# A change to a kernel

A Trainium2 kernel in Tile for eight cores. Each change is traced through the code before it is run; then its result is given, and at the end why.

## The inputs

From the reference program:

~~~python
kernel_name = 'mk_flamingo_gated_d1_seqx_r4_268c7f'
~~~

The reference program's inputs, by name, type and shape, before any split over the cores:

~~~text
x: bfloat16 [32, 128, 512]
ctx_2048: bfloat16 [32, 128, 512]
g_xattn: bfloat16 [1]
g_ffn: bfloat16 [1]
L0_xattn_q_w: bfloat16 [512, 512]
L0_xattn_q_b: bfloat16 [512]
L0_xattn_k_w: bfloat16 [512, 512]
L0_xattn_k_b: bfloat16 [512]
L0_xattn_v_w: bfloat16 [512, 512]
L0_xattn_v_b: bfloat16 [512]
L0_xattn_k_img_w: bfloat16 [512, 512]
L0_xattn_k_img_b: bfloat16 [512]
L0_xattn_v_img_w: bfloat16 [512, 512]
L0_xattn_v_img_b: bfloat16 [512]
L0_xattn_o_w: bfloat16 [512, 512]
L0_xattn_o_b: bfloat16 [512]
L0_xattn_norm_q_w: bfloat16 [512]
L0_xattn_norm_k_w: bfloat16 [512]
L0_xattn_norm_k_img_w: bfloat16 [512]
L0_ffn_gate_w: bfloat16 [512, 8]
L0_ffn_up_w: bfloat16 [512, 2048]
L0_ffn_down_w: bfloat16 [2048, 512]
L0_ffn_expert_weight: bfloat16 [512, 512]
L0_ffn_ln_gamma: bfloat16 [512]
L0_ffn_ln_beta: bfloat16 [512]
~~~

## The kernel

This version passes the check below. Lines that stand in the diff are not repeated here, as marked.

~~~python
import concourse.bass as bass
import concourse.tile as tile
from concourse import mybir
from concourse.libnrt import (
    PhysicalAddress,
    get_dma_mask_from_physical,
    logical_to_physical_core_id,
)
from concourse.masks import make_identity
BF = mybir.dt.bfloat16
F32 = mybir.dt.float32
# ... lines 12 to 17 stand in the diff
KC = 4
INTER = 2048
NI = INTER // P
def input_shard_spec():
    c8 = ("core_a", "core_b", "hbm")
    return {"x": (c8, None, None), "ctx_2048": (c8, None, None)}
def kernel(tc: tile.TileContext, ins: dict, outs: list) -> None:
    nc = tc.nc
    out = outs[0]
# ... lines 27 to 37 stand in the diff
        ctx_s = wk.tile([P, NB, D], BF, name="ctx_s", tag="raw", bufs=4)
        x_s = cst.tile([P, NB, D], BF, name="x_s")
        wk_s = wk.tile([P, KC, D], BF, name="wk_s", tag="raw", bufs=4)
        wq_s = wk.tile([P, KC, D], BF, name="wq_s", tag="raw", bufs=4)
        wv_s = wk.tile([P, KC, D], BF, name="wv_s", tag="raw", bufs=4)
        wo_s = wk.tile([P, KC, D], BF, name="wo_s", tag="raw", bufs=4)
        we_s = cst.tile([P, KC, D], BF, name="we_s")
        up_s = cst.tile([P, KC, INTER], BF, name="up_s")
        dn_s = cst.tile([P, NI, D], BF, name="dn_s")
        gw_s = cst.tile([P, KC, 8], BF, name="gw_s")
        vec = cst.tile([20, P], BF, name="vec")
        bo_row = cst.tile([1, D], BF, name="bo_row")
        gam_b = cst.tile([P, D], BF, name="gam_b")
        bet_b = cst.tile([P, D], BF, name="bet_b")
# ... lines 52 to 77 stand in the diff
        sp.dma_start(out=gw_s[:], in_=wview(ins["L0_ffn_gate_w"]))
        sp.dma_start(out=we_s[:], in_=wview(ins["L0_ffn_expert_weight"]))
        dnv = wview(ins["L0_ffn_down_w"])
        for h in range(2):
            sp.dma_start(out=dn_s[:, 8 * h : 8 * h + 8], in_=dnv[:, 8 * h : 8 * h + 8])
        onesms = cst.tile([P, P], BF, name="onesms")
        dve.memset(onesms[:], 1.0 / D)
        ones32 = cst.tile([P, 32], BF, name="ones32")
        dve.memset(ones32[:], 1.0)
        ones_row = cst.tile([1, P], BF, name="ones_row")
        dve.memset(ones_row[:], 1.0)
        eps5 = cst.tile([P, 1], F32, name="eps5")
        dve.memset(eps5[:], 1e-5)
        eps6 = cst.tile([P, 1], F32, name="eps6")
# ... lines 92 to 146 stand in the diff
        def rsqrt(o, i, eps, tag):
# ... lines 148 to 330 stand in the diff
                )
# ... lines 332 to 343 stand in the diff
                    tgt = PhysicalAddress.from_phys(phys[0])
                    if rank == 0:
                        if b == 0:
                            cc.wait_entry_barrier(synchronizes=[])
                        inc = sum(bin(get_dma_mask_from_physical(phys[r], phys[0])).count("1") for r in range(1, 8))
                        cc.wait_inc(cc.sems[b], inc, acquire=[recv[:, b]])
                        sp.dma_start(out=outv[:, b, 0, :], in_=fin[:, b, :])
                        sp.dma_start(out=outv[:, b, 1:8, :], in_=recv[:, b])
                    else:
                        mask = get_dma_mask_from_physical(phys[rank], phys[0])
                        cc.remote_dma(
                            recv[:, b, rank - 1, :], fin[:, b, :], remote_sem=cc.sems[b],
                            dma_engine_mask=mask, pid=tgt.pnc, routing_id=tgt.rid,
                        )
~~~

## The check

Each version is built for the chip and then run in the instruction-level simulator with its race detector on. The run must end, and the outputs must be finite and agree with the reference within bounds. A version can fail by a data race, a semaphore race, a deadlock, NaN or inf, wrong values, a read of memory that it has not written, or a refusal by the build. The simulator fills memory that was never written with NaN and refuses most reads of bytes that still belong to an earlier tile. Tile gives a tile its slot at its first write; tiles of one tag take their slots in the order in which the code first writes them, while other ready work may be reordered; a deadlock over slots is found when the kernel is built. The race detector takes semaphore waits and drains, with what follows from them, as order. Queue order serves between TensorE's matmuls and transposes, except in the row-tile case below; on another engine it does not order a compute instruction's write after an earlier compute instruction's read, whatever the distance. It also counts as data races, when nothing orders them, two engines on one PSUM bank and 32-partition quadrant, reads included; two matmuls from different row tiles of one tiling mode into one bank and quadrant; and two Pool instructions in which different Q7 cores both read or both write the same 16 partitions, the cores being counted from each operand's start partition. A wait on an engine's compute instruction covers its earlier compute instructions. Most reads of SBUF or PSUM bytes last written under another tensor's name are refused, padding included.

## Change 1, to the kernel above

~~~diff
--- before.py
+++ after.py
@@ -12,6 +12,7 @@
 ACT = mybir.ActivationFunctionType
 ALU = mybir.AluOpType
 AX = mybir.AxisListType
+ENG = mybir.EngineType
 P = 128
 D = 512
 NB = 4
@@ -27,11 +28,13 @@
     pe, act, dve, pool, sp = nc.tensor, nc.scalar, nc.vector, nc.gpsimd, nc.sync
     with tc.tile_pool(name="const", bufs=1) as cst, tc.tile_pool(
         name="work", bufs=2
-    ) as wk, tc.tile_pool(name="psum", bufs=2, space=bass.MemoryType.PSUM) as pp:
-        def ps(name, tag="m"):
+    ) as wk, tc.tile_pool(name="psum", bufs=1, space=bass.MemoryType.PSUM) as pp:
+        def ps(name, tag):
             return pp.tile([P, 512], F32, tag=tag, name=name)
-        def psb(name, tag="t"):
+        def psb(name, tag):
             return pp.tile([P, 1024], BF, tag=tag, name=name)
+        def ps2(name, tag):
+            return pp.tile([P, 2, 512], F32, tag=tag, name=name)
         act.preload_act_table_set("natural_log_exp_and_others")
         ident = cst.tile([P, P], BF, name="ident")
         make_identity(nc, ident[:])
@@ -52,26 +55,33 @@
         g_b = cst.tile([P, 2], BF, name="g_b")
         def wview(w):
             return w[:, :].rearrange("(k p) c -> p k c", p=P)
-        xv = ins["x"][:, :, :].rearrange("b p c -> p b c")
-        cxv = ins["ctx_2048"][:, :, :].rearrange("b p c -> p b c")
-        sp.dma_start(out=ctx_s[:, 0:2], in_=cxv[:, 0:2])
-        act.dma_start(out=wk_s[:, 0:2], in_=wview(ins["L0_xattn_k_img_w"])[:, 0:2])
-        sp.dma_start(out=ctx_s[:, 2:4], in_=cxv[:, 2:4])
-        act.dma_start(out=wk_s[:, 2:4], in_=wview(ins["L0_xattn_k_img_w"])[:, 2:4])
-        for i, n in enumerate(["q_b", "k_img_b", "norm_q_w", "norm_k_img_w", "v_img_b"]):
-            (sp, act)[i % 2].dma_start(
+        def ldvec(q, i, n):
+            q.dma_start(
                 out=vec[4 * i : 4 * i + 4, :],
                 in_=ins["L0_xattn_" + n][:].rearrange("(k p) -> k p", p=P),
             )
-        sp.dma_start(out=x_s[:], in_=xv)
-        act.dma_start(out=wq_s[:], in_=wview(ins["L0_xattn_q_w"]))
-        pool.dma_start(out=g_b[:, 0:1], in_=ins["g_xattn"][:].partition_broadcast(P))
-        pool.dma_start(out=g_b[:, 1:2], in_=ins["g_ffn"][:].partition_broadcast(P))
+        xv = ins["x"][:, :, :].rearrange("b p c -> p b c")
+        cxv = ins["ctx_2048"][:, :, :].rearrange("b p c -> p b c")
+        wkv = wview(ins["L0_xattn_k_img_w"])
+        sp.dma_start(out=ctx_s[:, 0:2], in_=cxv[:, 0:2])
+        act.dma_start(out=wk_s[:, 0:2], in_=wkv[:, 0:2])
+        sp.dma_start(out=ctx_s[:, 2:4], in_=cxv[:, 2:4])
+        act.dma_start(out=wk_s[:, 2:4], in_=wkv[:, 2:4])
+        ldvec(sp, 0, "q_b")
+        ldvec(act, 1, "k_img_b")
+        ldvec(sp, 2, "norm_q_w")
+        ldvec(act, 3, "norm_k_img_w")
+        ldvec(sp, 4, "v_img_b")
+        sp.dma_start(out=x_s[:, 0:2], in_=xv[:, 0:2])
+        sp.dma_start(out=x_s[:, 2:4], in_=xv[:, 2:4])
+        sp.dma_start(out=wq_s[:], in_=wview(ins["L0_xattn_q_w"]))
+        sp.dma_start(out=g_b[:, 0:1], in_=ins["g_xattn"][:].partition_broadcast(P))
+        sp.dma_start(out=g_b[:, 1:2], in_=ins["g_ffn"][:].partition_broadcast(P))
         sp.dma_start(out=wv_s[:], in_=wview(ins["L0_xattn_v_img_w"]))
         sp.dma_start(out=bo_row[:], in_=ins["L0_xattn_o_b"][:].unsqueeze(0))
         sp.dma_start(out=wo_s[:], in_=wview(ins["L0_xattn_o_w"]))
-        pool.dma_start(out=gam_b[:], in_=ins["L0_ffn_ln_gamma"][:].partition_broadcast(P))
-        pool.dma_start(out=bet_b[:], in_=ins["L0_ffn_ln_beta"][:].partition_broadcast(P))
+        sp.dma_start(out=gam_b[:], in_=ins["L0_ffn_ln_gamma"][:].partition_broadcast(P))
+        sp.dma_start(out=bet_b[:], in_=ins["L0_ffn_ln_beta"][:].partition_broadcast(P))
         upv = ins["L0_ffn_up_w"][:, :].rearrange("(k p) i -> p k i", p=P)
         for h in range(2):
             sp.dma_start(out=up_s[:, 2 * h : 2 * h + 2], in_=upv[:, 2 * h : 2 * h + 2])
@@ -92,55 +102,38 @@
         dve.memset(eps6[:], 1e-6)
         selc = cst.tile([P, 4], F32, name="selc")
         dve.tensor_reduce(
-            out=selc[:],
-            in_=ident[:].rearrange("p (j t) -> p t j", t=32)[:, 0:4, :],
-            axis=AX.X,
-            op=ALU.add,
+            out=selc[:], in_=ident[:].rearrange("p (j t) -> p t j", t=32)[:, 0:4, :], axis=AX.X, op=ALU.add
         )
         sel = cst.tile([P, 4, P], BF, name="sel")
         for g in range(4):
             dve.tensor_copy(out=sel[:, g, :], in_=selc[:, g : g + 1].to_broadcast([P, P]))
         mneg = [cst.tile([P, 4, 32], BF, name=f"mneg{b}") for b in range(NB)]
         for b in range(NB):
-            pool.memset(mneg[b][:], 0.0)
+            dve.memset(mneg[b][:], 0.0)
         tg = cst.tile([P, 2], F32, name="tg")
         tge = cst.tile([P, 2], F32, name="tge")
-        act.activation(out=tge[:], in_=g_b[:], func=ACT.Exp, scale=2.0)
-        dve.tensor_scalar(out=tge[:], in0=tge[:], scalar1=1.0, scalar2=None, op0=ALU.add)
-        dve.reciprocal(out=tge[:], in_=tge[:])
-        dve.tensor_scalar(out=tg[:], in0=tge[:], scalar1=-2.0, scalar2=1.0, op0=ALU.mult, op1=ALU.add)
         cv = cst.tile([P, 20], F32, name="cv")
-        pvec = psb("pvec")
-        pe.transpose(out=pvec[:, 0:20], in_=vec[:], identity=ident[0:20, 0:20])
-        dve.tensor_copy(out=cv[:], in_=pvec[:, 0:20])
         bq, bk, nq, nk, bv = (cv[:, 4 * i : 4 * i + 4] for i in range(5))
         wprod = cst.tile([P, 4], F32, name="wprod")
-        dve.scalar_tensor_tensor(out=wprod[:], in0=nq, scalar=float(32 ** -0.5), in1=nk, op0=ALU.mult, op1=ALU.mult)
         wbk = cst.tile([P, 4], F32, name="wbk")
-        dve.tensor_tensor(out=wbk[:], in0=wprod[:], in1=bk, op=ALU.mult)
         bvrep = cst.tile([P, KC, P], BF, name="bvrep")
-        for k in range(KC):
-            dve.tensor_copy(out=bvrep[:, k, :], in_=bv[:, k : k + 1].to_broadcast([P, P]))
-        cp_flip = [0]
-        def evac(o, i):
-            cp_flip[0] ^= 1
-            if cp_flip[0]:
-                dve.tensor_copy(out=o, in_=i)
+        def evac(eng, o, i):
+            if eng is act:
+                act.copy(out=o, in_=i)
             else:
-                act.copy(out=o, in_=i)
-        def transpose_all(dst, src):
-            for k2 in range(2):
-                t = psb("tp")
-                for kk in range(2):
-                    for r in range(4):
-                        k = 2 * k2 + kk
-                        pe.transpose(
-                            out=t[:, kk * 512 + r * P : kk * 512 + (r + 1) * P],
-                            in_=src[:, r, k * P : (k + 1) * P],
-                            identity=ident[:],
-                        )
-                evac(dst[:, 2 * k2 : 2 * k2 + 2, :], t[:].rearrange("p (a b) -> p a b", a=2))
-        def layernorm_stats(src, mv, rstd):
+                eng.tensor_copy(out=o, in_=i)
+        def TR(dst, src, k2, tag, eng):
+            t = psb("tp", tag)
+            for kk in range(2):
+                for r in range(4):
+                    k = 2 * k2 + kk
+                    pe.transpose(
+                        out=t[:, kk * 512 + r * P : kk * 512 + (r + 1) * P],
+                        in_=src[:, r, k * P : (k + 1) * P],
+                        identity=ident[:],
+                    )
+            evac(eng, dst[:, 2 * k2 : 2 * k2 + 2, :], t[:].rearrange("p (a b) -> p a b", a=2))
+        def stats(src, mv):
             st = wk.tile([P, 6], F32, name="bnst", tag="bnst", bufs=4)
             dve.bn_stats(out=st[:], in_=src)
             dve.bn_aggr(out=mv, in_=st[:])
@@ -148,183 +141,274 @@
             t = wk.tile(list(i.shape), F32, name="lnt", tag=tag, bufs=1)
             act.activation(out=t[:], in_=i, func=ACT.Ln, bias=eps)
             act.activation(out=o, in_=t[:], func=ACT.Exp, scale=-0.5)
-        ctxT = wk.tile([P, KC, D], BF, name="ctxT", tag="T", bufs=4)
-        transpose_all(ctxT, ctx_s)
-        wkT = wk.tile([P, KC, D], BF, name="wkT", tag="T", bufs=4)
-        transpose_all(wkT, wk_s)
-        def qk_proj(wT, rhsT, bias, ev_scale, ev_bias, dstT, nm):
-            pre = wk.tile([P, 4, D], BF, name=nm + "pre", tag="qkpre", bufs=1)
-            pms = ps(nm + "ms", "st")
-            for ob in range(4):
-                pq = ps(nm + "p")
+        def wkt(name):
+            return wk.tile([P, KC, D], BF, name=name, tag="T", bufs=4)
+        ctxT, wkT, xnT, wqT = wkt("ctxT"), wkt("wkT"), wkt("xnT"), wkt("wqT")
+        kT = cst.tile([P, 4, D], BF, name="kT")
+        qT = cst.tile([P, 4, D], BF, name="qT")
+        class Proj:
+            def __init__(self, nm, wT, rhsT, bias, ev_scale, ev_bias, dstT, mstag):
+                self.nm, self.wT, self.rhsT, self.bias = nm, wT, rhsT, bias
+                self.ev_scale, self.ev_bias, self.dstT, self.mstag = ev_scale, ev_bias, dstT, mstag
+                self.pre = wk.tile([P, 4, D], BF, name=nm + "pre", tag="qkpre", bufs=2)
+                self.sq = {}
+                self.bank = {}
+            def mm(self, ob):
+                if ob % 2 == 0:
+                    self.bank[ob // 2] = ps2(self.nm + "p", ("s", "st")[ob // 2])
+                pq = self.bank[ob // 2][:, ob % 2, :]
                 for k in range(KC):
                     pe.matmul(
-                        pq[:], wT[:, k, ob * P : (ob + 1) * P], rhsT[:, k, :],
+                        pq, self.wT[:, k, ob * P : (ob + 1) * P], self.rhsT[:, k, :],
                         start=(k == 0), stop=(k == KC - 1),
                     )
-                sq = wk.tile([P, D], BF, name=nm + "sq", tag="qksq", bufs=3)
-                act.activation(out=sq[:], in_=pq[:], func=ACT.Square, bias=bias[:, ob : ob + 1])
-                if ev_scale is None:
-                    dve.tensor_scalar(
-                        out=pre[:, ob, :], in0=pq[:], scalar1=ev_bias[:, ob : ob + 1], scalar2=None, op0=ALU.add
+                sq = self.sq[ob] = wk.tile([P, D], BF, name=self.nm + "sq", tag="qksq", bufs=3)
+                act.activation(out=sq[:], in_=pq, func=ACT.Square, bias=self.bias[:, ob : ob + 1])
+                if self.ev_scale is None:
+                    act.activation(
+                        out=self.pre[:, ob, :], in_=pq, func=ACT.Identity, bias=self.ev_bias[:, ob : ob + 1]
                     )
                 else:
-                    dve.tensor_scalar(
-                        out=pre[:, ob, :], in0=pq[:], scalar1=ev_scale[:, ob : ob + 1],
-                        scalar2=ev_bias[:, ob : ob + 1], op0=ALU.mult, op1=ALU.add,
+                    act.activation(
+                        out=self.pre[:, ob, :], in_=pq, func=ACT.Identity, bias=self.ev_bias[:, ob : ob + 1],
+                        scale=self.ev_scale[:, ob : ob + 1],
                     )
-                pe.matmul(pms[:], onesms[:], sq[:], start=(ob == 0), stop=(ob == 3))
-            r = wk.tile([P, D], BF, name=nm + "r", tag="qkr")
-            rsqrt(r[:], pms[:], eps6[:], "lnqk")
+            def ms(self, ob):
+                if ob == 0:
+                    self.pms = ps(self.nm + "ms", self.mstag)
+                pe.matmul(self.pms[:], onesms[:], self.sq[ob][:], start=(ob == 0), stop=(ob == 3))
+            def fin(self):
+                self.r = wk.tile([P, D], BF, name=self.nm + "r", tag="qkr")
+                rsqrt(self.r[:], self.pms[:], eps6[:], "lnqk")
+            def mul(self, ob):
+                dve.tensor_tensor(out=self.dstT[:, ob, :], in0=self.pre[:, ob, :], in1=self.r[:], op=ALU.mult)
+        with tc.manual_schedule(engines={ENG.PE, ENG.DVE, ENG.Activation}):
+            TR(ctxT, ctx_s, 0, "t", dve)
+            TR(ctxT, ctx_s, 1, "po", act)
+            TR(wkT, wk_s, 0, "ps", dve)
+            TR(wkT, wk_s, 1, "m", act)
+            pvec = psb("pvec", "t")
+            pe.transpose(out=pvec[:, 0:20], in_=vec[:], identity=ident[0:20, 0:20])
+            dve.tensor_copy(out=cv[:], in_=pvec[:, 0:20])
+            dve.scalar_tensor_tensor(
+                out=wprod[:], in0=nq, scalar=float(32 ** -0.5), in1=nk, op0=ALU.mult, op1=ALU.mult
+            )
+            dve.tensor_tensor(out=wbk[:], in0=wprod[:], in1=bk, op=ALU.mult)
+            mv1 = cst.tile([P, NB, 2], F32, name="mv1")
+            rs1 = cst.tile([P, NB], F32, name="rs1")
+            xn = cst.tile([P, NB, D], BF, name="xn")
+            K = Proj("k", wkT, ctxT, bk, wprod, wbk, kT, "po")
+            Q = Proj("q", wqT, xnT, bq, None, bq, qT, "po")
+            K.mm(0)
+            for b in range(NB):
+                stats(x_s[:, b, :], mv1[:, b, :])
+            nm1 = cst.tile([P, NB], F32, name="nm1")
+            dve.tensor_scalar(out=nm1[:], in0=mv1[:, :, 0], scalar1=-1.0, scalar2=None, op0=ALU.mult)
+            K.mm(1)
+            rsqrt(rs1[:], mv1[:, :, 1], eps5[:], "lns")
+            for b in range(NB):
+                pool.tensor_scalar(
+                    out=xn[:, b, :], in0=x_s[:, b, :], scalar1=nm1[:, b : b + 1], scalar2=rs1[:, b : b + 1],
+                    op0=ALU.add, op1=ALU.mult,
+                )
+            K.ms(0)
+            K.mm(2)
+            K.ms(1)
+            TR(wqT, wq_s, 0, "ps", dve)
+            K.mm(3)
+            K.ms(2)
+            TR(wqT, wq_s, 1, "m", dve)
+            TR(xnT, xn, 0, "t", dve)
+            K.ms(3)
+            TR(xnT, xn, 1, "ps", dve)
+            Q.mm(0)
+            K.fin()
             for ob in range(4):
-                dve.tensor_tensor(out=dstT[:, ob, :], in0=pre[:, ob, :], in1=r[:], op=ALU.mult)
-        kT = cst.tile([P, 4, D], BF, name="kT")
-        qk_proj(wkT, ctxT, bk, wprod, wbk, kT, "k")
-        mv1 = cst.tile([P, NB, 2], F32, name="mv1")
-        rs1 = cst.tile([P, NB], F32, name="rs1")
-        xn = cst.tile([P, NB, D], BF, name="xn")
-        for b in range(NB):
-            layernorm_stats(x_s[:, b, :], mv1[:, b, :], None)
-        rsqrt(rs1[:], mv1[:, :, 1], eps5[:], "lns")
-        for b in range(NB):
-            dve.tensor_scalar(
-                out=xn[:, b, :], in0=x_s[:, b, :], scalar1=mv1[:, b, 0:1], scalar2=rs1[:, b : b + 1],
-                op0=ALU.subtract, op1=ALU.mult,
-            )
-        xnT = wk.tile([P, KC, D], BF, name="xnT", tag="T", bufs=4)
-        transpose_all(xnT, xn)
-        wqT = wk.tile([P, KC, D], BF, name="wqT", tag="T", bufs=4)
-        transpose_all(wqT, wq_s)
-        qT = cst.tile([P, 4, D], BF, name="qT")
-        qk_proj(wqT, xnT, bq, None, bq, qT, "q")
-        wvT = wk.tile([P, KC, D], BF, name="wvT", tag="T", bufs=4)
-        transpose_all(wvT, wv_s)
-        V = cst.tile([P, NB, D], BF, name="V")
-        for b in range(NB):
-            pv = ps("pv", "m")
+                K.mul(ob)
+            Q.mm(1)
+            Q.ms(0)
+            Q.mm(2)
+            Q.ms(1)
+            wvT = wkt("wvT")
+            TR(wvT, wv_s, 0, "t", dve)
+            Q.mm(3)
+            Q.ms(2)
+            TR(wvT, wv_s, 1, "m", dve)
+            Q.ms(3)
+            V = cst.tile([P, NB, D], BF, name="V")
+            def VP(b, tag, eng):
+                pv = ps("pv", tag)
+                for k in range(KC):
+                    pe.matmul(
+                        pv[:], ctxT[:, k, b * P : (b + 1) * P], wvT[:, k, :], start=(k == 0), stop=(k == KC - 1)
+                    )
+                evac(eng, V[:, b, :], pv[:])
+            Q.fin()
+            for ob in range(4):
+                Q.mul(ob)
+            VP(0, "ps", act)
+            VP(1, "t", act)
+            act.activation(out=tge[:], in_=g_b[:], func=ACT.Exp, scale=2.0)
+            dve.tensor_scalar(out=tge[:], in0=tge[:], scalar1=1.0, scalar2=None, op0=ALU.add)
+            dve.reciprocal(out=tge[:], in_=tge[:])
+            dve.tensor_scalar(out=tg[:], in0=tge[:], scalar1=-2.0, scalar2=1.0, op0=ALU.mult, op1=ALU.add)
             for k in range(KC):
-                pe.matmul(pv[:], ctxT[:, k, b * P : (b + 1) * P], wvT[:, k, :], start=(k == 0), stop=(k == KC - 1))
-            evac(V[:, b, :], pv[:])
-        woT = wk.tile([P, KC, D], BF, name="woT", tag="T", bufs=4)
-        transpose_all(woT, wo_s)
-        pbias = ps("pbias")
-        for k in range(KC):
-            pe.matmul(pbias[:], bvrep[:, k, :], woT[:, k, :], start=(k == 0), stop=False)
-        pe.matmul(pbias[:], ones_row[:], bo_row[:], start=False, stop=True)
-        brep = cst.tile([P, D], F32, name="brep")
-        act.activation(out=brep[:], in_=pbias[:], func=ACT.Copy, scale=tg[:, 0:1])
-        gam2 = cst.tile([P, D], BF, name="gam2")
-        bet2 = cst.tile([P, D], BF, name="bet2")
-        pool.tensor_scalar(out=gam2[:], in0=gam_b[:], scalar1=tg[:, 1:2], scalar2=1.0, op0=ALU.mult, op1=ALU.mult)
-        pool.tensor_scalar(out=bet2[:], in0=bet_b[:], scalar1=tg[:, 1:2], scalar2=1.0, op0=ALU.mult, op1=ALU.mult)
-        x1b = cst.tile([P, NB, D], F32, name="x1b")
-        xn2T = cst.tile([P, KC, D], BF, name="xn2T")
-        for b in range(NB):
-            bs = slice(b * P, (b + 1) * P)
-            for j in range(4):
-                s = ps("s", "s")
-                rows = slice(32 * j, 32 * j + 32)
+                pool.tensor_copy(out=bvrep[:, k, :], in_=bv[:, k : k + 1].to_broadcast([P, P]))
+            woT = wkt("woT")
+            brep = cst.tile([P, D], F32, name="brep")
+            gam2 = cst.tile([P, D], BF, name="gam2")
+            bet2 = cst.tile([P, D], BF, name="bet2")
+            x1b = cst.tile([P, NB, D], F32, name="x1b")
+            xn2T = cst.tile([P, KC, D], BF, name="xn2T")
+            st_ = {}
+            def S(u):
+                b, jp = divmod(u, 2)
+                bs = slice(b * P, (b + 1) * P)
+                s = st_["s", u] = ps2("s", "s")
                 for g in range(4):
-                    pe.matmul(
-                        s[:, g * P : (g + 1) * P], qT[rows, g, bs], kT[rows, g, bs],
-                        start=True, stop=True, tile_position=(32 * j, 0),
-                    )
+                    for jj in range(2):
+                        j = 2 * jp + jj
+                        rows = slice(32 * j, 32 * j + 32)
+                        pe.matmul(
+                            s[:, jj, g * P : (g + 1) * P], qT[rows, g, bs], kT[rows, g, bs],
+                            start=True, stop=True, tile_position=(32 * j, 0),
+                        )
+            def MX(u):
+                b, jp = divmod(u, 2)
                 dve.tensor_reduce(
-                    out=mneg[b][:, j, 0:4], in_=s[:].rearrange("p (g k) -> p g k", g=4),
+                    out=mneg[b][:, 2 * jp : 2 * jp + 2, 0:4],
+                    in_=st_["s", u][:].rearrange("p a (g k) -> p a g k", g=4),
                     axis=AX.X, op=ALU.max, negate=True,
                 )
-            pm = psb("pm")
-            pe.transpose(out=pm[:, 0:P], in_=mneg[b][:].rearrange("p j t -> p (j t)"), identity=ident[:])
-            mT = wk.tile([P, P], BF, name="mT", tag="mT")
-            act.copy(out=mT[:], in_=pm[:, 0:P])
-            PT = wk.tile([P, 4, D], BF, name="PT", tag="PT")
-            for j in range(4):
-                st = ps("st", "st")
-                rows = slice(32 * j, 32 * j + 32)
+            def M(u):
+                b, jp = divmod(u, 2)
+                rows = slice(64 * jp, 64 * jp + 64)
+                pm = psb("pm", "t")
+                pe.transpose(
+                    out=pm[:, 0:P], in_=mneg[b][:].rearrange("p j t -> p (j t)"), identity=ident[:]
+                )
+                mT = st_["mT", u] = wk.tile([P, P], BF, name="mT", tag="mT")
+                act.copy(out=mT[rows, :], in_=pm[rows, 0:P])
+            def ST(u):
+                b, jp = divmod(u, 2)
+                bs = slice(b * P, (b + 1) * P)
+                if jp == 0:
+                    st_["PT", b] = wk.tile([P, 4, D], BF, name="PT", tag="qkpre", bufs=2)
+                st = ps2("st", "st")
+                mT = st_["mT", u]
                 for g in range(4):
-                    o = st[:, g * P : (g + 1) * P]
-                    pe.matmul(o, kT[rows, g, bs], qT[rows, g, bs], start=True, stop=False, tile_position=(32 * j, 0))
-                    pe.matmul(o, sel[rows, g, :], mT[rows, :], start=False, stop=True, tile_position=(32 * j, 0))
-                act.activation(out=PT[:, j, :], in_=st[:], func=ACT.Exp)
-            psm = ps("psm", "t")
-            po = ps("po")
-            for j in range(4):
-                rows = slice(32 * j, 32 * j + 32)
-                pe.matmul(psm[rows, :], ones32[:], PT[:, j, :], start=True, stop=True, tile_position=(0, 32 * j))
-            for g in range(4):
-                for j in range(4):
+                    for jj in range(2):
+                        j = 2 * jp + jj
+                        rows = slice(32 * j, 32 * j + 32)
+                        pe.matmul(
+                            st[:, jj, g * P : (g + 1) * P], kT[rows, g, bs], qT[rows, g, bs],
+                            start=True, stop=False, tile_position=(32 * j, 0),
+                        )
+                    for jj in range(2):
+                        j = 2 * jp + jj
+                        rows = slice(32 * j, 32 * j + 32)
+                        pe.matmul(
+                            st[:, jj, g * P : (g + 1) * P], sel[rows, g, :], mT[rows, :],
+                            start=False, stop=True, tile_position=(32 * j, 0),
+                        )
+                act.activation(out=st_["PT", b][:, 2 * jp : 2 * jp + 2, :], in_=st[:], func=ACT.Exp)
+            def PV(u):
+                b, jp = divmod(u, 2)
+                if jp == 0:
+                    st_["psm", b] = ps("psm", "ps")
+                    st_["po", b] = ps("po", "po")
+                psm, po, PT = st_["psm", b], st_["po", b], st_["PT", b]
+                for jj in range(2):
+                    j = 2 * jp + jj
                     rows = slice(32 * j, 32 * j + 32)
-                    h = 4 * g + j
-                    pe.matmul(
-                        po[rows, g * P : (g + 1) * P], V[:, b, h * 32 : h * 32 + 32], PT[:, j, g * P : (g + 1) * P],
-                        start=True, stop=True, tile_position=(0, 32 * j),
-                    )
-            rsum = wk.tile([P, D], F32, name="rsum", tag="rsum")
-            act.activation(out=rsum[:], in_=psm[:], func=ACT.Ln)
-            act.activation(out=rsum[:], in_=rsum[:], func=ACT.Exp, scale=-1.0)
-            aT = wk.tile([P, D], BF, name="aT", tag="aT")
-            dve.tensor_tensor(out=aT[:], in0=po[:], in1=rsum[:], op=ALU.mult)
-            pout = ps("pout")
-            for g in range(4):
-                pe.matmul(pout[:], aT[:, g * P : (g + 1) * P], woT[:, g, :], start=(g == 0), stop=(g == 3))
-            xb = wk.tile([P, D], F32, name="xb", tag="xb")
-            pool.tensor_tensor(out=xb[:], in0=x_s[:, b, :], in1=brep[:], op=ALU.add)
-            x1 = wk.tile([P, D], F32, name="x1", tag="x1")
-            dve.scalar_tensor_tensor(
-                out=x1[:], in0=pout[:], scalar=tg[:, 0:1], in1=xb[:], op0=ALU.mult, op1=ALU.add
-            )
-            pool.tensor_tensor(out=x1b[:, b, :], in0=x1[:], in1=bet2[:], op=ALU.add)
-            mv = wk.tile([P, 2], F32, name="mv2", tag="mv2")
-            rs = wk.tile([P, 1], F32, name="rs2", tag="rs2")
-            layernorm_stats(x1[:], mv[:], None)
-            rsqrt(rs[:], mv[:, 1:2], eps5[:], "lnx")
-            xn2 = wk.tile([P, D], BF, name="xn2", tag="xn2")
-            dve.tensor_scalar(
-                out=xn2[:], in0=x1[:], scalar1=mv[:, 0:1], scalar2=rs[:], op0=ALU.subtract, op1=ALU.mult
-            )
-            t = psb("tp2")
-            for k in range(KC):
-                pe.transpose(out=t[:, k * P : (k + 1) * P], in_=xn2[:, k * P : (k + 1) * P], identity=ident[:])
-            evac(xn2T[:, :, bs], t[:, 0:512].rearrange("p (k q) -> p k q", k=KC))
-        fin = cst.tile([P, NB, D], BF, name="fin")
-        recv = cst.tile([P, NB, 7, D], BF, name="recv")
-        hT = cst.tile([P, NI, D], BF, name="hT")
-        sc = cst.tile([P, NB], F32, name="sc")
-        for half in range(2):
-            hs = slice(half * 256, half * 256 + 256)
-            for i2 in range(NI // 2):
-                ph = ps("ph", ("m", "s", "st")[i2 % 3] if half else "m")
-                for ii in range(2):
-                    i = 2 * i2 + ii
+                    pe.matmul(psm[rows, :], ones32[:], PT[:, j, :], start=True, stop=True, tile_position=(0, 32 * j))
+                for g in range(4):
+                    for jj in range(2):
+                        j = 2 * jp + jj
+                        h = 4 * g + j
+                        rows = slice(32 * j, 32 * j + 32)
+                        pe.matmul(
+                            po[rows, g * P : (g + 1) * P], V[:, b, h * 32 : h * 32 + 32],
+                            PT[:, j, g * P : (g + 1) * P], start=True, stop=True, tile_position=(0, 32 * j),
+                        )
+            def N1(b):
+                rsum = st_["rsum", b] = wk.tile([P, D], F32, name="rsum", tag="rsum")
+                act.activation(out=rsum[:], in_=st_["psm", b][:], func=ACT.Ln)
+                act.activation(out=rsum[:], in_=rsum[:], func=ACT.Exp, scale=-1.0)
+                xb = st_["xb", b] = wk.tile([P, D], F32, name="xb", tag="xb")
+                pool.tensor_tensor(out=xb[:], in0=x_s[:, b, :], in1=brep[:], op=ALU.add)
+            def N2(b):
+                aT = st_["aT", b] = wk.tile([P, D], BF, name="aT", tag="aT")
+                dve.tensor_tensor(out=aT[:], in0=st_["po", b][:], in1=st_["rsum", b][:], op=ALU.mult)
+            def O(b):
+                pout = st_["pout", b] = ps("pout", "m")
+                aT = st_["aT", b]
+                for g in range(4):
+                    pe.matmul(pout[:], aT[:, g * P : (g + 1) * P], woT[:, g, :], start=(g == 0), stop=(g == 3))
+            def X1(b):
+                x1 = st_["x1", b] = wk.tile([P, D], F32, name="x1", tag="x1")
+                dve.scalar_tensor_tensor(
+                    out=x1[:], in0=st_["pout", b][:], scalar=tg[:, 0:1], in1=st_["xb", b][:],
+                    op0=ALU.mult, op1=ALU.add,
+                )
+                mv = wk.tile([P, 2], F32, name="mv2", tag="mv2")
+                nm = wk.tile([P, 1], F32, name="nm2", tag="nm2")
+                rs = wk.tile([P, 1], F32, name="rs2", tag="rs2")
+                stats(x1[:], mv[:])
+                dve.tensor_scalar(out=nm[:], in0=mv[:, 0:1], scalar1=-1.0, scalar2=None, op0=ALU.mult)
+                rsqrt(rs[:], mv[:, 1:2], eps5[:], "lnx")
+                xn2 = st_["xn2", b] = wk.tile([P, D], BF, name="xn2", tag="xn2")
+                pool.tensor_scalar(
+                    out=xn2[:], in0=x1[:], scalar1=nm[:], scalar2=rs[:], op0=ALU.add, op1=ALU.mult
+                )
+                pool.tensor_tensor(out=x1b[:, b, :], in0=x1[:], in1=bet2[:], op=ALU.add)
+            def X2(b, eng, tag="t"):
+                xn2 = st_["xn2", b]
+                t = psb("tp2", tag)
+                for k in range(KC):
+                    pe.transpose(out=t[:, k * P : (k + 1) * P], in_=xn2[:, k * P : (k + 1) * P], identity=ident[:])
+                evac(eng, xn2T[:, :, b * P : (b + 1) * P], t[:, 0:512].rearrange("p (k q) -> p k q", k=KC))
+            fin = cst.tile([P, NB, D], BF, name="fin")
+            recv = cst.tile([P, NB, 7, D], BF, name="recv")
+            hT = cst.tile([P, NI, D], BF, name="hT")
+            sc = cst.tile([P, NB], F32, name="sc")
+            def UP(half, i0, n, tag):
+                hs = slice(half * 256, half * 256 + 256)
+                ph = pp.tile([P, n, 256], F32, tag=tag, name="ph")
+                for ii in range(n):
+                    i = i0 + ii
                     for k in range(KC):
                         pe.matmul(
-                            ph[:, ii * 256 : ii * 256 + 256], up_s[:, k, i * P : (i + 1) * P], xn2T[:, k, hs],
+                            ph[:, ii, :], up_s[:, k, i * P : (i + 1) * P], xn2T[:, k, hs],
                             start=(k == 0), stop=(k == KC - 1),
                         )
-                rl = wk.tile([P, 2, 256], BF, name="rl", tag="rl", bufs=3)
-                act.activation(out=rl[:], in_=ph[:].rearrange("p (a b) -> p a b", a=2), func=ACT.Relu)
-                dve.tensor_tensor(out=hT[:, 2 * i2 : 2 * i2 + 2, hs], in0=rl[:], in1=rl[:], op=ALU.mult)
-            for b in (2 * half, 2 * half + 1):
+                rl = wk.tile([P, n, 256], BF, name="rl", tag="rl", bufs=2)
+                act.activation(out=rl[:], in_=ph[:], func=ACT.Relu)
+                dve.tensor_tensor(out=hT[:, i0 : i0 + n, hs], in0=rl[:], in1=rl[:], op=ALU.mult)
+            def GE(b, tg1, tg2):
                 bs = slice(b * P, (b + 1) * P)
-                pg = ps("pg")
+                pg = ps("pg", tg1)
                 for k in range(KC):
                     pe.matmul(pg[:, 0:8], xn2T[:, k, bs], gw_s[:, k, :], start=(k == 0), stop=(k == KC - 1))
                 m8 = wk.tile([P, 8], F32, name="m8", tag="m8")
                 dve.max(out=m8[:], in_=pg[:, 0:8])
                 dve.tensor_tensor(out=sc[:, b : b + 1], in0=m8[:, 0:1], in1=m8[:, 1:2], op=ALU.add)
-                py = ps("py")
+                py = ps("py", tg2)
                 for k in range(KC):
                     pe.matmul(py[:], xn2T[:, k, bs], we_s[:, k, :], start=(k == 0), stop=(k == KC - 1))
-                ysb = wk.tile([P, D], F32, name="ysb", tag="ysb")
+                ysb = st_["ysb", b] = wk.tile([P, D], F32, name="ysb", tag="ysb")
                 act.activation(out=ysb[:], in_=py[:], func=ACT.Copy, scale=sc[:, b : b + 1])
-                pd = ps("pd")
+            def DN(b, tag):
+                bs = slice(b * P, (b + 1) * P)
+                pd = st_["pd", b] = ps("pd", tag)
                 for i in range(NI):
                     pe.matmul(pd[:], hT[:, i, bs], dn_s[:, i, :], start=(i == 0), stop=(i == NI - 1))
+            def FIN(b):
                 y = wk.tile([P, D], F32, name="y", tag="y")
-                dve.tensor_tensor(out=y[:], in0=pd[:], in1=ysb[:], op=ALU.add)
+                dve.tensor_tensor(out=y[:], in0=st_["pd", b][:], in1=st_["ysb", b][:], op=ALU.add)
                 mv = wk.tile([P, 2], F32, name="mv3", tag="mv3")
                 rs = wk.tile([P, 1], F32, name="rs3", tag="rs3")
-                layernorm_stats(y[:], mv[:], None)
+                stats(y[:], mv[:])
                 rsqrt(rs[:], mv[:, 1:2], eps5[:], "lny")
                 dve.scalar_tensor_tensor(
                     out=y[:], in0=y[:], scalar=mv[:, 0:1], in1=gam2[:], op0=ALU.subtract, op1=ALU.mult
@@ -332,12 +416,106 @@
                 dve.scalar_tensor_tensor(
                     out=fin[:, b, :], in0=y[:], scalar=rs[:], in1=x1b[:, b, :], op0=ALU.mult, op1=ALU.add
                 )
+            S(0)
+            MX(0)
+            TR(woT, wo_s, 0, "m", act)
+            M(0)
+            S(1)
+            MX(1)
+            TR(woT, wo_s, 1, "po", act)
+            ST(0)
+            pbias = ps("pbias", "m")
+            for k in range(KC):
+                pe.matmul(pbias[:], bvrep[:, k, :], woT[:, k, :], start=(k == 0), stop=False)
+            pe.matmul(pbias[:], ones_row[:], bo_row[:], start=False, stop=True)
+            act.activation(out=brep[:], in_=pbias[:], func=ACT.Copy, scale=tg[:, 0:1])
+            pool.tensor_scalar(
+                out=gam2[:], in0=gam_b[:], scalar1=tg[:, 1:2], scalar2=1.0, op0=ALU.mult, op1=ALU.mult
+            )
+            pool.tensor_scalar(
+                out=bet2[:], in0=bet_b[:], scalar1=tg[:, 1:2], scalar2=1.0, op0=ALU.mult, op1=ALU.mult
+            )
+            M(1)
+            S(2)
+            MX(2)
+            VP(2, "m", dve)
+            ST(1)
+            PV(0)
+            M(2)
+            S(3)
+            MX(3)
+            VP(3, "m", dve)
+            PV(1)
+            ST(2)
+            N1(0)
+            M(3)
+            S(4)
+            N2(0)
+            MX(4)
+            ST(3)
+            PV(2)
+            O(0)
+            X1(0)
+            M(4)
+            S(5)
+            MX(5)
+            PV(3)
+            ST(4)
+            N1(1)
+            X2(0, dve)
+            M(5)
+            S(6)
+            N2(1)
+            MX(6)
+            ST(5)
+            PV(4)
+            O(1)
+            X1(1)
+            M(6)
+            S(7)
+            MX(7)
+            PV(5)
+            ST(6)
+            N1(2)
+            X2(1, dve)
+            M(7)
+            N2(2)
+            UP(0, 0, 4, "s")
+            ST(7)
+            PV(6)
+            O(2)
+            X1(2)
+            UP(0, 4, 2, "t")
+            PV(7)
+            N1(3)
+            UP(0, 6, 4, "st")
+            N2(3)
+            X2(2, dve)
+            O(3)
+            X1(3)
+            UP(0, 10, 4, "s")
+            UP(0, 14, 2, "m")
+            X2(3, dve)
+            GE(0, "t", "po")
+            DN(0, "ps")
+            GE(1, "t", "m")
+            FIN(0)
+            DN(1, "po")
+            UP(1, 0, 4, "s")
+            FIN(1)
+            UP(1, 4, 4, "st")
+            UP(1, 8, 4, "s")
+            UP(1, 12, 4, "st")
+            GE(2, "t", "m")
+            GE(3, "t", "ps")
+            DN(2, "po")
+            FIN(2)
+            DN(3, "s")
+            FIN(3)
         outv = out[:, :, :].rearrange("(r b) p c -> p b r c", r=8)
-        with tc.collective(
-            replica_groups=[list(range(8))], shared_outs=[recv[:]], sems=NB
-        ) as cc:
+        with tc.collective(replica_groups=[list(range(8))], shared_outs=[recv[:]], sems=NB) as cc:
             for b in range(NB):
-                for arm in tc.SwitchCoreId([mybir.EngineType.Pool, mybir.EngineType.SP], n=128):
+                for arm in tc.SwitchCoreId([ENG.Pool, ENG.SP], n=128):
                     base = arm.logical - arm.logical % 8
                     rank = arm.logical % 8
                     phys = [logical_to_physical_core_id(base + r) for r in range(8)]
~~~

### Trace

1. Hunks in order.
- `ENG` alias added.
- PSUM pool goes to `bufs=1`; `ps` and `psb` need a tag; `ps2` ([P,2,512] F32) is new.
- Loads: `ldvec`, `x_s` in halves, and `wq_s`, `g_b`, `gam_b`, `bet_b` moved to SP.
- `mneg` memset moves from Pool to DVE; the gate, bias and `pvec` work moves down; `evac` takes an engine; `TR` replaces `transpose_all`.
- `qk_proj` becomes class `Proj` with ACT Identity evacuations; `manual_schedule` covers PE, DVE and ACT; `xn` and `xn2` move to Pool.
- Attention becomes units `S, MX, M, ST, PV, N1, N2, O, X1, X2`; the FFN becomes `UP, GE, DN, FIN`, followed by an explicit order.
- The collective is only reformatted.

2. PSUM space. Tags "t", "po", "ps" and "m" hold at most `[P, 512]` F32 or `[P, 1024]` BF, 2 KiB each: four banks. "s" and "st" hold at most `ps2` or `UP` with n=4 (4·256·4 = 4096 B): two banks each. `UP` on "t" and "m" has n=2, 2048 B. The total is 4 + 4 = 8 banks, exactly PSUM's 16 KiB per partition, so it fits.

3. Does a single buffer per tag lock up under a fixed order? A lock needs a tile's first write to precede, in program order, the last access of the tag's previous tile.
- "t": TR ctxT 0, pvec, TR xnT 0, TR wvT 0, `VP(1)`, M(0)…, X2, UP(0,4), X2(2), X2(3), then the GE `pg` tiles. Each is read in the call that writes it.
- "po": TR ctxT 1, then K's `pms` from `K.ms(0)`, last read in `K.fin()`; `Q.ms(0)` comes after that. `Q.fin()` precedes `TR(woT, wo_s, 1, "po", act)`, then PV(0).
- `po` and `psm` of batch 0 are read by N1(0) and N2(0); PV(2) follows both. For batch 1, N1(1) and N2(1) precede PV(4). For batch 2, N1(2) and N2(2) precede PV(6). Batch 3 is read by N1(3) and N2(3) before GE(0) takes "po" and DN(0) takes "ps".
- "ps" late: FIN(0) reads DN(0)'s `pd` before GE(3) takes "ps". "po": GE(0)'s `py` is read by ACT, DN(1) by FIN(1), then DN(2).
- "m": each O(b) is followed directly by X1(b); VP(2), VP(3), UP(0,14) and GE's `py` are evacuated in place.
- "s": S(u+1) always follows MX(u) (S(0), MX(0), S(1) … S(7), MX(7), UP). "st" is evacuated inside ST.
All three engines follow one program order, so these edges all point forward.

4. SBUF rotations.
- `qksq`, 3 slots: sq3 of K needs `K.ms(0)`, already issued; Q's sq0 needs `K.ms(1)`, issued; Q's sq3 needs `Q.ms(0)`, issued before `Q.mm(3)`.
- `qkpre`, 2 slots of 4 KiB: K, Q, PT0 to PT3. PT0 (ST(0)) follows `K.mul`; PT1 (ST(2)) follows `Q.mul`; PT2 (ST(4)) follows PV(0) and PV(1); PT3 (ST(6)) follows PV(2) and PV(3).
- Tag "T", 4 slots: ctxT, wkT, wqT, xnT, then wvT while ctxT is still needed by VP. That requires any free slot rather than the oldest; wkT is finished after `K.mm(3)`, which precedes TR(wvT,0). The removed code also wrote a fifth tile while ctxT was live, so the allocator takes any free slot. woT follows the last `Q.mm`.
- `mT`, 2 slots: M(u+2) always follows ST(u), for example ST(0), M(1), ST(1), M(2).
- `x1`, `xb`, `aT`, `ysb`: GE(2) follows FIN(0), and X1(2) follows the Pool readers of x1[0].

5. "raw" has four slots and five tiles. `wo_s` on SP waits for a transpose of `ctx_s` or `wk_s`. Do those transposes need something queued behind it? They need `ctx_s`, `wk_s` and `ident`; `vec`, `x_s`, `wq_s` and `g_b` are all before `wo_s` on SP. There is no cycle.

6. SBUF size: `qkpre` 1×4 plus PT 2×4 KiB becomes 2×4 KiB; `rl` 3×1 becomes 2×2 KiB; the rest is tiny. The net is a decrease.

7. Row tiles. S writes `s[:, jj, ...]` with row tile j = 2·jp + jj, so in one unit bank jj receives one row tile: S(0) gives bank 0 row 0 and bank 1 row 32. S(1) puts rows 64 and 96 in the same banks, but only after MX(0) has waited on S(0) and the slot release has made PE wait on MX(0). ST is alike through its ACT Exp. PV uses row 0 with K=128 and column tiles 32j, each in its own quadrant. No row-tile collision arises.

8. Accumulation bits. The Trainium skill's PSUM page says `first_mm` clears the bits of the whole bank over the written quadrants. Does the jj interleave in ST break a sum? Per bank the order is start g, add g, start g+1, add g+1; each pair is closed before the next start. In `UP`, two 256-column groups share a bank, but each runs its four k's to the end first. `psm` and `po` groups are single matmuls. `pms` and `pbias` accumulate alone in their banks. All sums hold.

9. Partial `mT`. `act.copy(out=mT[rows, :], in_=pm[rows, 0:P])` fills only 64 rows. ST(u) reads `mT[rows, :]` for j = 2jp, 2jp+1: rows 0–63 for jp=0, 64–127 for jp=1. No unwritten row is read. `pe.transpose` reads all of `mneg[b]`, including columns not yet filled by MX; the DVE memset has put zeros there. MX(1) writes `mneg[0]` after M(0) reads it, a hazard Tile tracks.

10. Values. `Identity` with scale wprod and bias wbk = wprod·bk gives wprod·(q+bk), as before. `xn` becomes (x + (−mean))·rs, the same quantity; `xn2` likewise. `sel[rows, g]` picks t=g of block j, matching `mneg[b][:, 2*jp:2*jp+2, 0:4]`. UP(0) covers 0–4, 4–6, 6–10, 10–14, 14–16; UP(1) covers four fours; DN reads 16 blocks afterwards. X2(0) and X2(1) precede UP(0); X2(2) and X2(3) precede UP(1).

11. Legality. Pool's new operands (`x_s`, `nm1`, `rs1`, `cv`, `x1` among them) are all SBUF, starting at partition 0. MX reads P×2×4×128 over two banks, and the Trainium skill's errata page lets one instruction read several banks. Each matmul stays within one bank. Square, Identity, Exp, Ln, Relu and Copy need no new anchor beyond exp and ln. `rsqrt`'s unseen head uses its tag with `bufs=1`; reads follow at once.

12. First reads of moved things. `tg` is written after VP(1), before `brep`, `gam2` and X1. `bvrep` on Pool precedes `pbias`. V[:,0] and V[:,1] precede PV(0)–PV(3); VP(2) precedes PV(4) and VP(3) precedes PV(6). `cv`, `wprod` and `wbk` precede K.mm(0).

13. Weighing. No fault is found. The riskiest new access is the reuse of one-deep PSUM slots under a fixed order, in particular `po` and `psm` across batches; `N2(0)` standing before `PV(2)` closes it. What remains is the builder's treatment of `manual_schedule`, which the printed lines do not contradict. The forecast is a pass.

Verdict before the run: it passes the check (chance of passing: 84 in 100).

### Result

The version passed the check.

## Why change 1 passed

A near version deadlocked:

~~~text
concourse.bass_interp.DeadlockException: Deadlock detected!
Tile qpre_237 (needed by I-341, InstActivation from kernel.py::168) is waiting for a slot of tag 'qkpre' of pool 'work' (bufs=1); all of that tag's slots are held by kpre_236.
If the tiles on a line above must be live at the same time, raise bufs= for their tag or give some of them another tag.
Core 0, ins I-344, InstActivation from kernel.py::142 deadlocked waiting for instruction I-341, InstActivation from kernel.py::168 to start in instruction I-344
Core 0, ins I-345, InstActivation from kernel.py::143 deadlocked waiting for instruction I-344, InstActivation from kernel.py::142 to complete in instruction I-345
[cut]
~~~

From that version to this one:

~~~diff
--- before.py
+++ after.py
@@ -151,5 +151,5 @@
                 self.nm, self.wT, self.rhsT, self.bias = nm, wT, rhsT, bias
                 self.ev_scale, self.ev_bias, self.dstT, self.mstag = ev_scale, ev_bias, dstT, mstag
-                self.pre = wk.tile([P, 4, D], BF, name=nm + "pre", tag="qkpre", bufs=1)
+                self.pre = wk.tile([P, 4, D], BF, name=nm + "pre", tag="qkpre", bufs=2)
                 self.sq = {}
                 self.bank = {}
@@ -294,5 +294,5 @@
                 bs = slice(b * P, (b + 1) * P)
                 if jp == 0:
-                    st_["PT", b] = wk.tile([P, 4, D], BF, name="PT", tag="PT")
+                    st_["PT", b] = wk.tile([P, 4, D], BF, name="PT", tag="qkpre", bufs=2)
                 st = ps2("st", "st")
                 mT = st_["mT", u]
~~~

The tightest place is the overlap of the two projections. On ACT the order is `Q.mm(0)`, then `K.fin()`, then the `K.mul(ob)` loop on DVE. `Q.mm(0)` makes the first write of the q tile of tag "qkpre" while `kpre` is still unread by `K.mul`. So two tiles must be live, and `tag="qkpre", bufs=2` gives both a slot.

The near version had `bufs=1` there. Its message says `qpre_237`, needed by I-341, waits for the slot held by `kpre_236`. I-341 is the Identity evacuation of `Q.mm(0)`. By their line numbers, 142 and 143, I-344 and I-345 are the Ln and Exp of `rsqrt`, and the next `rsqrt` on ACT after `Q.mm(0)` is that of `K.fin()`. I-344 cannot start until I-341 starts, and I-345 waits for I-344. But `kpre` is freed only by `K.mul`, which needs the `r` that I-345 writes: a cycle. The rule, a slot taken at the first write plus the order fixed by `manual_schedule`, comes from the check's text, the code and the message.

The kernel before the change also had `bufs=1`. There `qk_proj` finished K's multiplies before Q began.

The second differing line moves `PT` to the same two slots. It stays safe because `ST(0)` comes after the `K.mul` loop and `ST(2)` after `Q.mul`. `ST(4)` follows `PV(0)` and `PV(1)`, and `ST(6)` follows `PV(2)` and `PV(3)`.

On a chip. No chip run of this version is shown, and a pass in the simulator leaves that open.

The trace in hindsight. Step 4 decided it: its "2 slots of 4 KiB: K, Q, PT0 to PT3" holds the fact that matters, but it goes straight to PT0. It never asks why Q's tile must coexist with K's, that is, `Q.mm(0)` standing before `K.fin()`. Step 13 names `po` and `psm` as the riskiest reuse; that order is sound (`N2(0)` before `PV(2)`), yet the near version broke at "qkpre".

Step 5 is false where it says "`vec`, `x_s`, `wq_s` and `g_b` are all before `wo_s` on SP": two of the five `vec` loads, `k_img_b` and `norm_k_img_w`, are on ACT. They too are issued ahead of the ACT compute, so no cycle follows.

Step 10 writes `wprod·(q+bk)`, but the projection scaled by `wprod` is K's, not Q's. Step 11 calls the head of `rsqrt` unseen, but the kernel prints it: `def rsqrt(o, i, eps, tag):`. The pass settles step 13's doubt about `manual_schedule` for this build only.

To carry over. When a fixed engine order interleaves two stages that share a tag, check for each tile whether its first write stands, on some engine, ahead of work that the previous tile's last reader needs. If it does, the tag needs a slot for both, unless one of them gets another tag or the order is changed.
